# A change to a kernel

A Trainium2 kernel in raw Bass. Each change is traced through the code before it is run; then its result is given, and at the end why.

## The inputs

From the reference program:

~~~python
kernel_name = 'mk_decoder_preln_d1_seqx_r4_1f12a7'
~~~

The reference program's inputs, by name, type and shape:

~~~text
x: float32 [4, 1024, 256]
ctx_1024: float32 [4, 77, 256]
itok_BxS_1_4095: int32 [4, 1024]
L0_attn_in_proj_w: float32 [1024, 256]
L0_attn_conv_w: float32 [512, 1, 4]
L0_attn_x_proj_w: float32 [96, 512]
L0_attn_dt_proj_w: float32 [512, 64]
L0_attn_dt_proj_b: float32 [512]
L0_attn_A_log: float32 [512, 16]
L0_attn_D: float32 [512]
L0_attn_out_proj_w: float32 [256, 512]
L0_xattn_Wq: float32 [256, 256]
L0_xattn_bq: float32 [256]
L0_xattn_Wk: float32 [256, 256]
L0_xattn_bk: float32 [256]
L0_xattn_Wv: float32 [256, 256]
L0_xattn_bv: float32 [256]
L0_xattn_Wo: float32 [256, 256]
L0_xattn_bo: float32 [256]
L0_ffn_gate_w: float32 [8, 256]
L0_ffn_gate_up_w: float32 [8, 2048, 256]
L0_ffn_down_w: float32 [8, 256, 1024]
~~~

## The kernel

This version passes the check below. Parts that the changes do not touch are left out, as marked.

~~~python
import numpy as np
import concourse.bass as bass
from concourse import mybir
from collections import namedtuple
from contextlib import ExitStack
F32, BF16, I32, U32 = mybir.dt.float32, mybir.dt.bfloat16, mybir.dt.int32, mybir.dt.uint32
ACT = mybir.ActivationFunctionType
ALU = mybir.AluOpType
AXX = mybir.AxisListType.X
P = 128
BANK = 512
EPS = 1e-5
EXP_LIMIT = 30.0
EXP_LN = "natural_log_exp_and_others"
# ... lines 15 to 21 stand in the diff
        ("m_bxT", 6144), ("m_a_ring", 3072), ("m_delta1", 2048), ("m_uT1", 2048), ("m_c_bc", 8192),
        ("m_h_ring", 4096), ("m_xc", 2048), ("m_hc_ring", 4096), ("m_zT0", 2048), ("m_zT1", 2048), ("m_ygT", 2048),
        ("m_w_x", 512), ("m_w_dt", 512), ("m_xd_rows", 512), ("m_x_res", 1024), ("m_w_out", 1024), ("m_diag", 512),
        ("m_ident", 128), ("m_wconv", 16), ("m_negA", 64), ("m_dvec", 8), ("m_xd_bias", 8), ("m_stats", 24),
        ("m_mv", 8), ("m_rstd", 8), ("m_nmean", 8), ("m_tail", 16), ("m_tail_sum", 16), ("m_tail_tmp", 16),
        ("m_bT", 128), ("m_carry", 64),]
ATTENTION_MAP = {
    "m_w_in": [
# ... lines 30 to 39 left out
    "m_bxT": [
        ("t_xn", 1024), ("t_xnT", 1024), ("t_q", 1024), ("t_q_rot", 1024), ("t_rope_a", 512), ("t_rope_b", 512),
        ("t_xn2T", 1024),],
    "m_a_ring": [
# ... lines 44 to 51 left out
        ("t_xn2s", 2048),],
    "m_zT1": [
        ("t_xa2", 1024), ("t_xa3", 1024), ("t_xa4", 1024),],
    "m_w_x": [
# ... lines 56 to 67 stand in the diff
            at_name += width
    return found, at
# ... lines 70 to 77 stand in the diff
    R = dtproj_w.shape[0]
    KD = DM // P
    KE = ED // P
    CT = BANK
    TI = CT // P
    HALVES = T // CT
    NCH = NB * HALVES
    STEPS = N * KE
    TOTAL = NCH * STEPS
# ... lines 87 to 90 left out
    G = 4
    NG = N // G
    xv = x.rearrange("b (c i p) d -> (b c) p i d", p=P, i=TI)
    x1v = x1.rearrange("b (c i p) d -> (b c) p i d", p=P, i=TI)
# ... lines 95 to 105 stand in the diff
        w_out = place("m_w_out", [P, KE, DM])
        wconv = place("m_wconv", [P, KE, KC])
        negA = place("m_negA", [P, KE, N])
        dvec = place("m_dvec", [P, KE])
# ... lines 110 to 129 left out
        bxT = place("m_bxT", [P, BXT, TI, ED])
        a_ring = place("m_a_ring", [P, A_RING, CT])
        h_ring = place("m_h_ring", [P, 2, KE, CT])
        hc_ring = place("m_hc_ring", [P, HC, 2, CT])
# ... lines 134 to 140 stand in the diff
        blank, blanked, diag_ready = sem("m_blank"), sem("m_blanked"), sem("m_diag_ready")
        negA_ready = sem("m_negA_ready")
        ln_step, log_done, rstd_ready, xn_ready = sem("m_ln_step"), sem("m_log_done"), sem("m_rstd_ready"), sem("m_xn_ready")
        xt_done, in_done, z_done = sem("m_xt_done"), sem("m_in_done"), sem("m_z_done")
# ... lines 145 to 169 left out
        def bank(kind, c, i=0):
            return ps[:, J + bank_of[kind][i], :]
# ... lines 172 to 175 left out
        def slots(body, attend):
            for h in range(-2, NCH + 1):
                for s in range(STEPS):
                    body(h, s, STEPS * h + s, 0 <= h + 1 < NCH, 0 <= h < NCH, h - 1 >= 0)
                    for g in ATTEND_AT.get((h - NCH, s), ()):
                        attend(g)
            for g in range(0, parts.last):
# ... lines 183 to 196 left out
        block = ctx.enter_context(nc.Block())
        @block.sync
        def _(sp):
            sp.dma_start(x_in[:], xv[0]).then_inc(x_loaded, 16)
            sp.dma_start(ident[:], ident_c).then_inc(w_in_loaded, 16)
            sp.dma_start(w_in[:], in_w.rearrange("(c p) e -> p c e", p=P)).then_inc(w_in_loaded, 16)
            xw = xproj_w.rearrange("(c p) f -> p c f", p=P)
            for dst, src in [(wconv[:], conv_w.rearrange("(c p) k -> p c k", p=P)),
# ... lines 205 to 207 left out
                             (w_dt[0:R, :], dtproj_w), (w_dt[R:R + 1, :], dtproj_b),
                             (negA[:], a_log.rearrange("(c p) n -> p c n", p=P)), (dvec[:], d_vec),
                             (w_out[:], out_w.rearrange("(c p) d -> p c d", p=P))]:
                sp.dma_start(dst, src).then_inc(consts, 16)
            def c_rows(h):
                return c_rows_dram[(h + 1) // HALVES, :, ((h + 1) % HALVES) * CT:((h + 1) % HALVES + 1) * CT]
            def load_c(h, g):
                if h >= 0:
                    sp.wait_ge(hc_done, (STEPS * h + (g + 1) * G * KE) // 2)
# ... lines 217 to 219 left out
            for h in range(-1, NCH + 1):
# ... lines 221 to 224 left out
                if h == NCH - 1:
# ... lines 226 to 228 left out
                    sp.wait_ge(a_ready, STEPS * (NCH - 1))
                    sp.wait_ge(bxT_ready, STEPS * (NCH - 1))
                    sp.wait_ge(x1_stored, 16 * 2)
                    parts.load_constants(sp)
# ... lines 233 to 251 left out
        def _(pool):
# ... lines 253 to 256 left out
            p.memset(xd_bias[ONE_ROW:ONE_ROW + 1, :], 1.0).then_inc(blanked, 1)
            pool.wait_ge(blanked, 1)
# ... lines 259 to 285 left out
            def slot(h, s, at, has_p, has_s, has_e):
# ... lines 287 to 292 left out
                if has_p:
                    if c == 0 and s == 0:
                        pool.wait_ge(consts, N_CONST)
# ... lines 296 to 313 left out
        def _(act):
# ... lines 315 to 326 left out
            def scale_u(k):
                c, n, i = k // STEPS, k % STEPS // KE, k % KE
                row = k // KE
# ... lines 330 to 333 left out
                if i == 0 and row >= BXT:
                    act.wait_ge(bx_done, KE * (row - BXT) + KE)
# ... lines 336 to 343 left out
            def slot(h, s, at, has_p, has_s, has_e):
# ... lines 345 to 354 left out
                if has_p:
# ... lines 356 to 359 left out
                    if c == 0 and s == XT_AT[1] + 1:
                        act.wait_ge(consts, N_CONST)
# ... lines 362 to 390 left out
                if has_p:
                    if s == XP_AT + KE:
                        if c == 0:
                            act.wait_ge(blanked, 1)
# ... lines 395 to 409 left out
                    for e in range(KE):
                        if s == UT_AT[e] + 1:
                            if e == 0 and c >= 2:
                                act.wait_ge(bxT_ready, STEPS * (c - 1))
# ... lines 414 to 418 left out
        def _(dve):
            v = nc.vector
            def scan(k):
                c, n, e = k // STEPS, k % STEPS // KE, k % KE
                row = k // KE
# ... lines 424 to 453 left out
            def slot(h, s, at, has_p, has_s, has_e):
# ... lines 455 to 471 left out
                if has_e and s in GATE_AT:
                    dve.wait_ge(y_done, STEPS * h)
                    dve.wait_ge(z_silu, h)
                    for i in (0, 1) if s == GATE_AT[0] else (2, 3):
                        z = zT[(h - 1) % 2][:, i, :]
                        v.tensor_tensor(z, ps[:, Y + i, :], z, ALU.mult).then_inc(gated, 1)
                if has_p:
                    if c == 0 and s == 0:
                        dve.wait_ge(consts, N_CONST)
# ... lines 481 to 489 left out
                    for e in range(KE):
                        if s == DT_AT[e] + 1:
                            dve.wait_ge(dt_done, KE * c + e + 1)
                            if c >= 2:
                                dve.wait_ge(a_ready, STEPS * (c - 1))
# ... lines 495 to 510 left out
        def _(pe):
# ... lines 512 to 520 left out
            def bx(k):
                row, e = k // KE, k % KE
                if e == 0:
                    pe.wait_ge(bxT_ready, TI * row + TI)
# ... lines 525 to 537 left out
            def d_term(c, e):
                if c == 0 and e == 0:
                    pe.wait_ge(diag_ready, KE)
                for i in range(TI):
                    last = t.matmul(ps[:, Y + i, e * P:(e + 1) * P], xc[:, e, i * P:(i + 1) * P], diag[:, e, :],
                                    start=False, stop=False, skip_group_check=True)
                last.then_inc(d_done, 1)
            def slot(h, s, at, has_p, has_s, has_e):
                c = h + 1
                if 0 <= at + 1 < TOTAL:
                    bx(at + 1)
                if has_s or (h == NCH and s < LAG):
                    base = STEPS * h
# ... lines 551 to 562 left out
                if has_p:
                    if c == 0 and s == XP_AT:
                        pe.wait_ge(consts, N_CONST)
# ... lines 566 to 628 left out
            turn = parts.pe_program(pe)
            def attend(g):
                if g == ATTEND_AT[0, 6][0]:
                    pe.wait_ge(scan_done, TOTAL)
                if g == -1:
                    pe.wait_ge(gated, TI * NCH)
                if g == 0:
                    for n in range(2):
# ... lines 637 to 643 stand in the diff
    NH, HD, E = 16, 16, gate_w.shape[1]
    HP = NH // 2
    KD = DM // P
    CH = BANK
    TI = CH // P
    NC = NBR * T // CH
# ... lines 650 to 652 left out
    UNITS = v_mask_c.shape[1]
# ... lines 654 to 663 left out
    NT = NC * TI
    HT = 2 * TI
    TOTAL = HT * NC
    HALVES = 2 * NC
    FIRST, LAST = -2 * HT, TOTAL + 2 * HT + 1
    P_RING, T_RING = 3, 3
    START, ANGLES = -HT, -HT - 3
    x1c = x1.rearrange("b (c i p) d -> (b c) p i d", p=P, i=TI)
    xn2c = xn2.rearrange("(c i p) d -> c p i d", i=TI, p=P)
    x2c = x2.rearrange("b (c i p) d -> (b c) p i d", p=P, i=TI)
    X_RING = 5
    xa = [place(f"t_xa{n}", [P, TI, DM]) for n in range(X_RING)]
    wq_sb, wk_sb, wv_sb, wo_sb = (place(f"t_{n}", [P, KD, DM]) for n in ("wq", "wk", "wv", "wo"))
    bq_bc, bv_bc, bo_bc = (place(f"t_{n}", [P, DM]) for n in ("bq", "bv", "bo"))
# ... lines 678 to 682 left out
    pos_i, pos_f = place("t_pos_i", [P, NC * TI], I32), place("t_pos_f", [P, NC * TI])
    ang, turns, sin_t, cos_t, tmp_t = (place(f"t_trig{i}", [P, NC * TI, HD // 2]) for i in range(5))
# ... lines 685 to 695 left out
    route, rec = place("t_route", [P, 3 * E + E * TI]), place("t_rec", [P, NT, 2, 2])
# ... lines 697 to 700 left out
    pos_f32, pos_u = place("t_pos_f32", [P, 2, TI]), place("t_pos_u", [P, 2, 2, TI], U32)
    steps = place("t_steps", [1, 2, STEPS])
    count_i, tiles_i, pairs_i = (place(f"t_{n}", [1, E], I32) for n in ("count_i", "tiles_i", "pairs_i"))
    tiles, pairs, pstart, pend, send, hop1, hop2, dp = (
        place(f"t_{n}", [1, E]) for n in ("tiles", "pairs", "pstart", "pend", "send", "hop1", "hop2", "dp"))
    full = place("t_full", [1, E + 1])
    passed, hops = place("t_passed", [1, STEPS, E]), place("t_hops", [1, STEPS, E])
    eid, first = place("t_eid", [1, STEPS]), place("t_first", [1, STEPS])
    S_BANK, J_BANK, O_BANK, T_BANK = 0, 4, 5, 6
    angle_consts, k_consts, consts = sem("t_angle_consts"), sem("t_k_consts"), sem("t_consts")
# ... lines 711 to 720 left out
    s_done, max_done, exp_done = sem("t_s_done"), sem("t_max_done"), sem("t_exp_done")
# ... lines 722 to 724 left out
    rk_done, rstep, placed, scattered = sem("t_rk_done"), sem("t_rstep"), sem("t_placed"), [sem("t_scattered0"), sem("t_scattered1")]
    blanked, zeroed, tabled = sem("t_blanked"), sem("t_zeroed"), sem("t_tabled")
# ... lines 727 to 730 left out
    jobs_at = [[("XT", 0, 1), ("XT", 1, 1)], [("Q", 0, 1)], [("Q", 1, 1), ("NT", 0, -2)], [("NT", 1, -2)],
               [("LG", 0, -2)], [("OUT", 0, -1)], [("OUT", 1, -1), ("QT", 0, 1)],
               [("QT", 1, 1), ("RK", 0, -2)]]
    def jobs(g):
        return [(kind, g // HT + ahead, i) for kind, i, ahead in jobs_at[g % HT] if 0 <= g // HT + ahead < NC]
    nth = {job: n for n, job in enumerate(job for g in range(FIRST, LAST) for job in jobs(g))}
# ... lines 737 to 747 left out
    def scores_of(g):
        two = ps[:, S_BANK + 2 * (g % 2):S_BANK + 2 * (g % 2) + 2, 0:HM]
        return two.rearrange("p a (h m) -> p a h m", m=M)
    job_bank = ps[:, J_BANK, :]
    def load_x(sp, c):
        if c:
            sp.wait_ge(x_loaded, 16 * c)
        sp.dma_start(xa[c % X_RING][:], x1c[c]).then_inc(x_loaded, 16)
    def load_constants(sp):
        load_x(sp, 0)
        for loaded, pairs in (
                (angle_consts, [(pos_i[:], pos), (inv_freq[:], inv_freq_c)]),
                (k_consts, [(ctx_rep[:, c, :, r * M:(r + 1) * M],
                             ctx_t[c * P:(c + 1) * P, :].rearrange("p (b m) -> p b m", m=M))
                            for c in range(KD) for r in range(REP)] +
                 [(wk_sb[:], wk.rearrange("(c p) e -> p c e", p=P)), (bk_col[:], bk), (mask[:], head_mask_c)]),
                (consts, [(wv_sb[:], wv.rearrange("(c p) e -> p c e", p=P)),
                          (bv_bc[:], bv.unsqueeze(0).to_broadcast([P, DM])), (v_mask[:], v_mask_c),
                          (wq_sb[:], wq.rearrange("(c p) e -> p c e", p=P)),
                          (bq_bc[:], bq.unsqueeze(0).to_broadcast([P, DM])),
                          (wo_sb[:], wo.rearrange("(c p) e -> p c e", p=P)),
                          (gw_sb[:], gate_w.rearrange("(c p) e -> p c e", p=P)),
                          (bo_bc[:], bo.unsqueeze(0).to_broadcast([P, DM])),
# ... lines 771 to 773 left out
        sp.dma_start(slots.rearrange("(p j) d -> p (j d)", p=P), blank_c).then_inc(blanked, 16)
        load_x(sp, 1)
    def keep_chunks(sp):
        for c in range(2, X_RING):
            load_x(sp, c)
        sp.wait_ge(zeroed, 1)
# ... lines 780 to 785 stand in the diff
            if c:
                sp.wait_ge(xn2_kept, 16 * c)
            sp.dma_start(xn2c[c], xn2s[:, c % 2, :, :]).then_inc(xn2_kept, 16)
# ... lines 789 to 799 stand in the diff
            for u in range(UNITS):
                pool.wait_ge(v_evac, (b * UNITS + u) // 2 + 1)
                v = v_all[:, b, u, :].rearrange("p (a h d) -> p a h d", a=2, d=HD)
# ... lines 803 to 828 left out
        def scatter(c):
            pool.wait_ge(placed, c + 1)
            if c == 0:
                pool.wait_ge(blanked, 16 * 3)
            for k in range(2):
                for i in range(TI):
                    nc.gpsimd.indirect_dma_start(
                        out=slots, out_offset=bass.IndirectOffsetOnAxis(ap=pos_u[:, c % 2, k, i:i + 1], axis=0),
                        in_=rec[:, c * TI + i, k, :], in_offset=None).then_inc(scattered[c % 2], 16)
        def slot(g):
            c, q = g // HT, g % HT
            if g == START:
                nc.gpsimd.memset(zero_rows[:], 0.0).then_inc(zeroed, 1)
                pool.wait_ge(consts, N_CONST)
            if g == -2:
                mask_values(0)
            if 0 <= g - 1 < TOTAL:
                normalise(g - 1)
            if 0 <= c + 1 < NC and q in (3, 4, 5):
                for k in (2 * (q - 3), 2 * (q - 3) + 1):
                    rope(c + 1, k)
            if 0 <= c < NC and q == 1:
                pool.wait_ge(xn_ready, TI * c + TI)
                tt(xa[c % X_RING][:], xa[c % X_RING][:], bo_bc[:].unsqueeze(1).to_broadcast([P, TI, DM]),
# ... lines 853 to 855 left out
            if q == 0 and 0 <= c - 3 < NC:
                scatter(c - 3)
        return slot
    def act_program(act):
# ... lines 860 to 875 left out
        def turned(h, u):
# ... lines 877 to 880 left out
            a.activation(pT[0:n, k % T_RING, :], ps[0:n, T_BANK + k % 2, :], ACT.Copy).then_inc(tr_evac, 1)
        def head_out(h):
# ... lines 883 to 885 left out
            a.activation(oT[:, h // 2 % 2, h % 2, :], ps[:, O_BANK, :], ACT.Copy).then_inc(o_evac, 1)
        def keys_and_angles():
            act.wait_ge(k_consts, N_K)
            for c in range(KD):
                act.wait_ge(k_done, c + 1)
                a.activation(kT[:, c, :], ps[:, O_BANK, 0:NBR * M], ACT.Identity,
# ... lines 892 to 897 left out
        def slot(g):
# ... lines 899 to 907 left out
            for kind, k, i in jobs(g):
# ... lines 909 to 913 left out
                if kind == "QT":
                    act.wait_ge(qt_done, KD * k + i + 1)
                    if k >= 2:
                        act.wait_ge(s_done, HT * (k - 2) + HT)
# ... lines 918 to 931 left out
    def dve_program(dve):
# ... lines 933 to 962 left out
        def measure(c, i, st, chain):
            v.bn_stats(st[:, i, :], xa[c % X_RING][:, i, :]).then_inc(chain, 1)
# ... lines 965 to 982 left out
        def maxima(g):
            dve.wait_ge(s_done, g + 1)
# ... lines 985 to 1025 left out
        def place(c):
            dve.wait_ge(rk_done, c + 1)
            v.tensor_tensor(base[:, c % 2, :], job_bank[:, E * TI:E * TI + E],
                            base[:, (c + 1) % 2, :] if c else index_cap, ALU.add)
            then(v.tensor_tensor(where[:], job_bank[:, 0:E * TI].rearrange("p (e i) -> p e i", e=E),
                                 over_i(base[:, (c + 1) % 2, :] if c else index_cap), ALU.add))
            then(v.tensor_tensor(at[:], one[:], where[:].unsqueeze(1).to_broadcast([P, 2, E, TI]), ALU.mult))
            v.sem_inc(emptied, 1)
            then(v.reduce_sum(pos_f32[:], at[:].rearrange("p k e i -> p k i e"), AXX))
            if c >= 2:
                dve.wait_ge(scattered[c % 2], 16 * 2 * TI * (c // 2))
            v.tensor_copy(pos_u[:, c % 2, :, :], pos_f32[:]).then_inc(placed, 1)
        def list_steps():
            last = base[0:1, (NC + 1) % 2, :]
# ... lines 1040 to 1044 left out
            then(v.tensor_copy(tiles[:], tiles_i[:]))
# ... lines 1046 to 1049 left out
            then(v.tensor_scalar(pstart[:], pstart[:], float(PAIRS), None, ALU.min))
            then(v.tensor_scalar(pend[:], pend[:], float(PAIRS), None, ALU.min))
            then(v.memset(full[:, E:E + 1], 0.0))
            then(v.tensor_tensor(full[:, 0:E], pend[:], pstart[:], ALU.subtract))
            then(v.scalar_tensor_tensor(out=tiles[:], in0=full[:, 0:E], scalar=-2.0, in1=tiles[:],
                                        op0=ALU.mult, op1=ALU.add))
            then(v.tensor_tensor_scan(send[:], ones, tiles[:], 0.0, ALU.mult, ALU.add))
            then(v.tensor_scalar(hop1[:], full[:, 0:E], -2.0 * P, float(CAP), ALU.mult, ALU.add))
            then(v.tensor_scalar(hop2[:], tiles[:], -float(P), float(CAP), ALU.mult, ALU.add))
            then(v.tensor_tensor(dp[:], full[:, 1:E + 1], full[:, 0:E], ALU.subtract))
            then(v.scalar_tensor_tensor(out=hop2[:], in0=dp[:], scalar=2.0 * P, in1=hop2[:], op0=ALU.mult, op1=ALU.add))
            for lo, n, ends, hop in ((0, PAIRS, pend, hop1), (PAIRS, SINGLES, send, hop2)):
                wide = [1, n, E]
                then(v.tensor_tensor(passed[:, lo:lo + n, :], steps[:, 0, lo:lo + n].unsqueeze(2).to_broadcast(wide),
                                     ends[:].unsqueeze(1).to_broadcast(wide), ALU.is_ge))
                then(v.tensor_tensor(hops[:, lo:lo + n, :], passed[:, lo:lo + n, :],
                                     hop[:].unsqueeze(1).to_broadcast(wide), ALU.mult))
            then(v.reduce_sum(eid[:], passed[:], AXX))
            then(v.reduce_sum(first[:], hops[:], AXX))
            then(v.tensor_tensor(first[:], first[:], steps[:, 1, :], ALU.add))
# ... lines 1070 to 1077 stand in the diff
            if g == ANGLES:
                angles()
            if g == START:
                dve.wait_ge(consts, N_CONST)
            if g == START + 1:
                key_blocks()
            if 0 <= g - 1 < TOTAL:
                recip(g - 1)
            if 0 <= g + 1 < TOTAL:
                maxima(g + 1)
            for kind, k, i in jobs(g):
# ... lines 1089 to 1094 left out
                if kind == "OUT":
                    dve.wait_ge(out_done, 2 * k + i + 1)
                    dve.wait_ge(bo_added, k + 1)
                    x = xa[k % X_RING][:, 2 * i:2 * i + 2, :]
# ... lines 1099 to 1106 left out
            if q == 7 and 0 <= c - 1 < NC:
# ... lines 1108 to 1111 left out
            if q in (4, 5) and 0 <= c - 2 < NC:
                choose(c - 2, q - 4)
            if q == 7 and 0 <= c - 2 < NC:
                share_out(c - 2)
                place(c - 2)
            if q == 1 and 0 <= c - 2 < NC:
# ... lines 1118 to 1121 left out
            if 0 <= c + 2 < NC:
# ... lines 1123 to 1136 left out
    def pe_program(pe):
        t = nc.tensor
        def keys():
            pe.wait_ge(k_consts, N_K)
            for c in range(KD):
                if c:
                    pe.wait_ge(k_evac, c)
                for n in range(KD):
                    last = t.matmul(ps[:, O_BANK, 0:NBR * M], wk_sb[:, n, c * P:(c + 1) * P], ctx_rep[:, n, :, 0:M],
                                    start=(n == 0), stop=(n == KD - 1))
                last.then_inc(k_done, 1)
        def values(f):
            if f == 0:
                pe.wait_ge(k_evac, KD)
                pe.wait_ge(consts, N_CONST)
            else:
                pe.wait_ge(v_evac, f)
            for i in range(2):
                b, u = (2 * f + i) // UNITS, (2 * f + i) % UNITS
                for n in range(KD):
                    last = t.matmul(ps[:, O_BANK, i * DM:(i + 1) * DM],
# ... lines 1158 to 1160 left out
        def turned(src, done):
            for i in range(TI):
                last = t.transpose(job_bank[:, i * P:(i + 1) * P], src(i), ident[:])
# ... lines 1164 to 1171 left out
        def job(kind, c, i):
# ... lines 1173 to 1186 left out
            if kind == "NT":
                pe.wait_ge(xn2_ready, TI * c + TI)
                turned(lambda j: xn2s[:, c % 2, j, i * P:(i + 1) * P], nt_done)
            if kind == "LG":
                wait_emptied(pe, "NT", c, 1)
# ... lines 1192 to 1204 left out
        def scores(g):
# ... lines 1206 to 1210 left out
            for n in range(2):
                last = t.matmul(ps[:, S_BANK + 2 * (g % 2) + n, 0:HM], qT[:, c % 2, hf, i * P:(i + 1) * P],
                                k_blk[:, hf, c // CB, n * HM:(n + 1) * HM], start=True, stop=True)
            last.then_inc(s_done, 1)
        def turn(h, u):
# ... lines 1216 to 1220 left out
            for i in range(TI):
                last = t.transpose(ps[0:n, T_BANK + k % 2, i * P:(i + 1) * P],
                                   probs[:, h % P_RING, i, u * P:u * P + n], ident[:])
            last.then_inc(tr_done, 1)
        def times_v(h, u):
# ... lines 1226 to 1234 left out
            t.matmul(ps[:, O_BANK, :], v_all[0:n, b, u, h % 2 * P:(h % 2 + 1) * P], pT[0:n, k % T_RING, :],
                     start=(u == 0), stop=(u == UNITS - 1)).then_inc(pv_done, 1)
        def slot(g):
            if g == -1:
                pe.wait_ge(k_blocks, KD * HP)
            if 0 <= g + 1 < TOTAL:
# ... lines 1241 to 1244 left out
            ahead = 1 if g < TOTAL else 0
# ... lines 1246 to 1252 left out
                keys()
            for f in range(V_FILLS):
                if g == VALUES_AT[f]:
# ... lines 1256 to 1300 stand in the diff
        y_done, y_ready, added = sem("e_y_done"), sem("e_y_ready"), sem("e_added")
        def gu_bank(s, g, which):
# ... lines 1303 to 1349 stand in the diff
                        out=out, out_offset=bass.IndirectOffsetOnAxis(ap=who[:, tile:tile + 1], axis=0),
                        in_=y[:, s % 2, i, :], in_offset=None, compute_op=ALU.add).then_inc(added, 16)
            for s in range(X_RING - 1):
                gather(s)
            for s in range(STEPS):
                if s + X_RING - 1 < STEPS:
                    gather(s + X_RING - 1)
                scatter(s)
# ... lines 1358 to 1364 stand in the diff
                                     ACT.Copy).then_inc(xT_ready, 1)
            def gelu(s, g):
                k = first_group[s] + g
                act.wait_ge(gu_done, k + 1)
                if k >= 2:
                    act.wait_ge(h_ready, k - 1)
                nc.scalar.activation(gact[:, k % 2, :], gu_bank(s, g, 0), ACT.Gelu).then_inc(g_ready, 1)
            turn_x(0)
            for s in range(STEPS):
                gelu(s, 0)
                if s + 1 < STEPS:
# ... lines 1376 to 1379 left out
        def _(dve):
            def times_up(s, g):
                k = first_group[s] + g
# ... lines 1383 to 1385 left out
                n = chunks_of[s]
                nc.vector.tensor_tensor(h_out(s, g), gact[:, k % 2, :].rearrange("p (f t) -> p f t", f=n),
                                        gu_bank(s, g, 1).rearrange("p (f t) -> p f t", f=n),
                                        ALU.mult).then_inc(h_ready, 1)
# ... lines 1390 to 1397 stand in the diff
            for s in range(STEPS):
                times_up(s, 0)
                if s:
                    weigh(s - 1)
                for g in range(1, groups_of[s]):
                    times_up(s, g)
            weigh(STEPS - 1)
# ... lines 1405 to 1413 stand in the diff
                for c in range(KD):
                    for i in range(n):
                        last = t.transpose(ps[:, X_BANK, (c * n + i) * P:(c * n + i + 1) * P],
                                           xg[:, s % X_RING, i, c * P:(c + 1) * P], ident[:])
# ... lines 1418 to 1424 stand in the diff
                    for which in range(2):
# ... lines 1426 to 1432 stand in the diff
                e = pe.value_load(tables[0:1, 0, s:s + 1], min_val=0, max_val=E - 1)
                pe.wait_ge(w2_loaded, pe.value_load(tables[0:1, 2, s:s + 1], min_val=16, max_val=16 * E))
# ... lines 1435 to 1441 stand in the diff
                                        start=(f == 0), stop=(f == KF - 1))
                last.then_inc(y_done, 1)
            turn_x(0)
            for s in range(STEPS):
                pe.wait_ge(w1_loaded[s % W1_RING], 16 * KD * (s // W1_RING + 1))
# ... lines 1447 to 1450 left out
                if s + 1 < STEPS:
# ... lines 1452 to 1454 left out
            down(STEPS - 1)
def decoder_layer(nc, a, out):
    NB, T, DM = a["x"].shape
    N = a["a_log"].shape[1]
    NTOK = NB * T
    E, F2 = a["gate_up_w"].shape[0], a["gate_up_w"].shape[2]
    NT = NTOK // P
    c_rows = nc.dram_tensor("c_rows", (NB, N, T), F32).ap()
    x1 = nc.dram_tensor("x1", (NB, T, DM), F32).ap()
# ... lines 1464 to 1478 stand in the diff
    i = {k: np.asarray(v) for k, v in inputs.items()}
    B, T, D = i["x"].shape
    ED, _, KC = i["L0_attn_conv_w"].shape
    N = i["L0_attn_A_log"].shape[1]
    E = i["L0_ffn_gate_w"].shape[0]
    HD = 16
    NTOK = B * T
    NT = NTOK // P
# ... lines 1487 to 1489 left out
    M = i["ctx_1024"].shape[1]
    G = -(-(P // HD) * M // P)
    v_rows = (np.arange(G) * P + np.arange(P)[:, None]) // M
    arrays = dict(
        x=i["x"], in_w=i["L0_attn_in_proj_w"].T, conv_w=i["L0_attn_conv_w"][:, 0, :], xproj_w=i["L0_attn_x_proj_w"].T,
        dtproj_w=i["L0_attn_dt_proj_w"].T, dtproj_b=i["L0_attn_dt_proj_b"].reshape(1, ED),
        a_log=i["L0_attn_A_log"], d_vec=i["L0_attn_D"].reshape(ED // P, P).T, out_w=i["L0_attn_out_proj_w"].T,
        ident=np.eye(P, dtype=f32),
        ctx_t=i["ctx_1024"].reshape(-1, D).T, pos=i["itok_BxS_1_4095"].reshape(NT, P).T,
        wq=i["L0_xattn_Wq"].T, wk=i["L0_xattn_Wk"].T, wv=i["L0_xattn_Wv"].T, wo=i["L0_xattn_Wo"].T,
        bq=i["L0_xattn_bq"], bk=i["L0_xattn_bk"].reshape(D // P, P).T, bv=i["L0_xattn_bv"], bo=i["L0_xattn_bo"],
# ... lines 1501 to 1505 left out
        rec=np.stack([np.arange(NTOK).reshape(NT, P).T.repeat(2, 1).reshape(P, NT, 2), np.zeros((P, NT, 2))], 3).astype(f32),
        blank=np.stack([NTOK + np.arange(NSLOTS) % P, np.zeros(NSLOTS)], 1).astype(f32).reshape(P, -1),
        steps=np.stack([np.append(np.arange(PAIRS), np.arange(SINGLES)),
                        np.append(2 * P * np.arange(PAIRS), P * np.arange(SINGLES))]).astype(f32)[None],
        gate_up_w=i["L0_ffn_gate_up_w"].transpose(0, 2, 1), down_w=i["L0_ffn_down_w"].transpose(0, 2, 1),
    )
    arrays = {k: np.ascontiguousarray(v) for k, v in arrays.items()}
    nc = bacc.Bacc("TRN2", target_bir_lowering=False, num_devices=1)
    aps = {k: nc.dram_tensor(f"in_{k}", v.shape, mybir.dt.from_np(v.dtype), kind="ExternalInput").ap()
           for k, v in arrays.items()}
    out = nc.dram_tensor("out_0", (NTOK + P, D), F32, kind="ExternalOutput").ap()
    decoder_layer(nc, aps, out)
    r = run_bass_kernel_spmd(nc, [{f"in_{k}": v for k, v in arrays.items()}], core_ids=[0])
    return r.results[0]["out_0"][0:NTOK].reshape(B, T, D)
~~~

## The check

Each version is built for the chip and then run in the instruction-level simulator with its race detector on. The run must end, and the outputs must be finite and agree with the reference within bounds. A version can fail by a data race, a semaphore race, a deadlock, NaN or inf, wrong values, a read of memory that it has not written, or a refusal by the build. The simulator fills memory that was never written with NaN and refuses most reads of bytes that still belong to an earlier tile.

## Change 1, to the kernel above

~~~diff
--- before.py
+++ after.py
@@ -15,7 +15,8 @@
 SILU = "silu_and_others"
 PAIRS, SINGLES = 31, 9
 STEPS = PAIRS + SINGLES
-W1_RING = 6
+W1_RING, W1_AHEAD = 6, 2
+M_RING, M_AHEAD = 8, 4
 NSLOTS = 8 * 4096 + 2 * P * 40
 STATE_MAP = [
         ("m_w_in", 2048), ("m_x_in", 1024), ("m_xnT", 1024), ("m_u", 2048), ("m_delta0", 2048), ("m_uT0", 2048),
@@ -56,12 +57,21 @@
         ("t_rank_w", 256), ("t_zero_rows", 256), ("t_steps", 80), ("t_passed", 320), ("t_hops", 320), ("t_eid", 40),
         ("t_first", 40),],
 }
+EXPERTS_MAP = {
+    "m_w_in": [
+        ("e_w1_2", 4096), ("e_w1_3", 4096), ("e_xg", 2048),],
+    "m_bxT": [
+        ("e_w1_0", 4096), ("e_xT", 1024), ("e_gact", 1024),],
+    "m_a_ring": [
+        ("e_w1_1", 4096), ("e_w2", 16384), ("e_w1_4", 4096), ("e_w1_5", 4096), ("e_hT", 4096), ("e_y", 1024),
+        ("e_meta", 144), ("e_who", 72),],
+}
 def offsets():
     found, at = {}, 0
     for name, width in STATE_MAP:
         found[name] = at
         at += width
-    for under, names in ATTENTION_MAP.items():
+    for under, names in [*ATTENTION_MAP.items(), *EXPERTS_MAP.items()]:
         at_name = found[under]
         for name, width in names:
             found[name] = at_name
@@ -70,8 +80,9 @@
 MAP, ARENA = offsets()
 ATTEND_AT = {(-1, 60): range(-16, -9), (0, 0): (-9,), (0, 6): (-8,), (0, 21): (-7,), (0, 22): (-6,), (0, 23): (-5,),
              (0, 24): (-4,), (0, 51): (-3,), (0, 53): (-2,), (0, 55): (-1,)}
+Weights = namedtuple("Weights", "w1 w2 meta w1_loaded w2_loaded meta_loaded load_w1 load_w2 load_meta")
 Parts = namedtuple("Parts", "load_constants keep_chunks pool_program act_program dve_program pe_program first last")
-def mamba_phase(nc, x, in_w, conv_w, xproj_w, dtproj_w, dtproj_b, a_log, d_vec, out_w, ident_c, c_rows_dram, x1, attention):
+def mamba_phase(nc, place, ident, x, in_w, conv_w, xproj_w, dtproj_w, dtproj_b, a_log, d_vec, out_w, ident_c, c_rows_dram, x1, attention):
     NB, T, DM = x.shape
     ED, KC = conv_w.shape
     N = a_log.shape[1]
@@ -95,11 +106,6 @@
     with ExitStack() as ctx:
         def sem(name):
             return ctx.enter_context(nc.semaphore(name))
-        start = -(-nc.sbuf_base // 32) * 32
-        ctx.enter_context(nc.sbuf_tensor("arena", [P, ARENA], F32))
-        def place(name, shape, dt=F32):
-            return nc.alloc_sbuf_tensor_at(name, shape, dt, offset=start + 4 * MAP[name])
-        ident = place("m_ident", [P, P])
         w_in = place("m_w_in", [P, KD, 2 * ED])
         w_x = place("m_w_x", [P, KE, P])
         w_dt = place("m_w_dt", [R + 1, ED])
@@ -134,7 +140,7 @@
         carry = place("m_carry", [P, N, KE])
         c_bc = place("m_c_bc", [P, N, CT])
         ps = ctx.enter_context(nc.psum_tensor("m_ps", [P, 8, BANK], F32))
-        parts = attention(place, sem, ident, ps)
+        parts = attention(sem, ident, ps)
         Y, BX, J = 0, 4, 6
         x_loaded, w_in_loaded, consts = sem("m_x_loaded"), sem("m_w_in_loaded"), sem("m_consts")
         res_loaded, x1_stored = sem("m_res_loaded"), sem("m_x1_stored")
@@ -637,7 +643,7 @@
                         pe.wait_ge(emptied[n], fills[n])
                 turn(g)
             slots(slot, attend)
-def attention_parts(nc, place, sem, ident, ps, x1, ctx_t, pos, wq, wk, wv, wo, bq, bk, bv, bo, head_mask_c, v_mask_c,
+def attention_parts(nc, place, weights, sem, ident, ps, x1, ctx_t, pos, wq, wk, wv, wo, bq, bk, bv, bo, head_mask_c, v_mask_c,
                     inv_freq_c, gate_w, rank_c, route_c, rec_c, blank_c, steps_c, x2, xn2, spare, slots, tables):
     NBR, T, DM = x1.shape
     M = ctx_t.shape[1] // NBR
@@ -780,6 +786,9 @@
         for rows in spare:
             sp.dma_start(rows, zero_rows[:]).then_inc(blanked, 16)
         for c in range(NC):
+            if c == NC - 1:
+                sp.wait_ge(s_done, TOTAL)
+                weights.load_w2(sp, 0)
             wait_emptied(sp, "OUT", c, 1)
             sp.dma_start(x2c[c], xa[c % X_RING][:]).then_inc(x2_stored, 16)
             sp.wait_ge(xn2_ready, TI * c + TI)
@@ -789,11 +798,16 @@
             if c + X_RING < NC:
                 sp.wait_ge(x2_stored, 16 * (c + 1))
                 load_x(sp, c + X_RING)
+        sp.wait_ge(tabled, 3)
+        for r in range(W1_AHEAD):
+            weights.load_w1(sp, r)
+        sp.wait_ge(blanked, 16 * 3)
+        for n in range(2):
+            sp.wait_ge(scattered[n], 16 * NT)
+        for r in range(M_AHEAD):
+            weights.load_meta(sp, r)
         sp.wait_ge(x2_stored, 16 * NC)
         sp.wait_ge(xn2_kept, 16 * NC)
-        for n in range(2):
-            sp.wait_ge(scattered[n], 16 * NT)
-        sp.wait_ge(blanked, 16 * 3)
     def pool_program(pool):
         tt = nc.gpsimd.tensor_tensor
         def mask_values(b):
@@ -1070,8 +1084,8 @@
             then(v.tensor_scalar(full[:, 0:1], full[:, 0:1], 2.0 * P, None, ALU.mult))
             then(v.tensor_scalar(first[:, PAIRS:STEPS], first[:, PAIRS:STEPS], full[:, 0:1], None, ALU.add))
             then(v.tensor_scalar(eid[:], eid[:], float(E - 1), None, ALU.min))
-            v.tensor_copy(tables[:, 0, :], eid[:])
-            v.tensor_copy(tables[:, 1, :], first[:])
+            v.tensor_copy(tables[:, 0, :], eid[:]).then_inc(tabled, 1)
+            v.tensor_copy(tables[:, 1, :], first[:]).then_inc(tabled, 1)
             v.tensor_scalar(tables[:, 2, :], eid[:], 16.0, 16.0, ALU.mult, ALU.add).then_inc(tabled, 1)
         def slot(g):
             c, q = g // HT, g % HT
@@ -1256,45 +1270,57 @@
                     values(f)
         return slot
     return Parts(load_constants, keep_chunks, pool_program, act_program, dve_program, pe_program, FIRST, LAST)
-def load_w1(sp, s, tables, gate_up_w, w1, w1_loaded):
-    E, D = gate_up_w.shape[0], gate_up_w.shape[1]
-    e = sp.value_load(tables[0:1, 0, s:s + 1], min_val=0, max_val=E - 1)
-    for c in range(D // P):
-        sp.dma_start(w1[:, s % W1_RING, c, :],
-                     gate_up_w[bass.ds(e, 1), c * P:(c + 1) * P, :].rearrange("a p f -> (a p) f")).then_inc(w1_loaded[s % W1_RING], 16)
-def experts_phase(nc, xn2, slots, tables, gate_up_w, down_w, ident_c, out):
+def tiles_of(s):
+    return (2 * s, 2 * s + 1) if s < PAIRS else (PAIRS + s,)
+def expert_weights(place, sem, tables, slots, gate_up_w, down_w):
     E, D, F2 = gate_up_w.shape
-    F = F2 // 2
-    KD, KF = D // P, F // P
-    X_RING, M_RING, M_AHEAD = 4, 8, 4
+    KD, KF = D // P, F2 // 2 // P
     NSLOT = slots.shape[0]
-    tiles_of = [(2 * k, 2 * k + 1) for k in range(PAIRS)] + [(2 * PAIRS + k,) for k in range(SINGLES)]
-    TILES = tiles_of[-1][-1] + 1
-    chunks_of = [KF // 4 if len(tiles) == 2 else KF // 2 for tiles in tiles_of]
+    w1 = [place(f"e_w1_{n}", [P, KD, F2]) for n in range(W1_RING)]
+    w2 = place("e_w2", [P, E, KF, D])
+    meta = place("e_meta", [P, 2 * PAIRS + SINGLES, 2])
+    w1_loaded = [sem(f"e_w1_loaded{i}") for i in range(W1_RING)]
+    w2_loaded = sem("e_w2_loaded")
+    meta_loaded = [sem(f"e_meta_loaded{i}") for i in range(M_RING)]
+    def load_w1(sp, s):
+        e = sp.value_load(tables[0:1, 0, s:s + 1], min_val=0, max_val=E - 1)
+        for c in range(KD):
+            sp.dma_start(w1[s % W1_RING][:, c, :], gate_up_w[bass.ds(e, 1), c * P:(c + 1) * P, :].rearrange(
+                "a p f -> (a p) f")).then_inc(w1_loaded[s % W1_RING], 16)
+    def load_w2(sp, e):
+        if e:
+            sp.wait_ge(w2_loaded, 16 * e)
+        sp.dma_start(w2[:, e, :, :], down_w[e].rearrange("(c p) d -> p c d", p=P)).then_inc(w2_loaded, 16)
+    def load_meta(sp, s):
+        row = sp.value_load(tables[0:1, 1, s:s + 1], min_val=0, max_val=NSLOT - 2 * P)
+        n, lo = len(tiles_of(s)), tiles_of(s)[0]
+        sp.dma_start(meta[:, lo:lo + n, :], slots[bass.ds(row, n * P), :].rearrange("(i p) d -> p i d", p=P)) \
+            .then_inc(meta_loaded[s % M_RING], 16)
+    return Weights(w1, w2, meta, w1_loaded, w2_loaded, meta_loaded, load_w1, load_w2, load_meta)
+def experts_phase(nc, place, ident, weights, xn2, tables, out):
+    w1, w2, meta = weights.w1, weights.w2, weights.meta
+    w1_loaded, w2_loaded, meta_loaded = weights.w1_loaded, weights.w2_loaded, weights.meta_loaded
+    _, E, KF, D = w2.shape
+    F = KF * P
+    KD = D // P
+    X_RING = 4
+    TILES = 2 * PAIRS + SINGLES
+    chunks_of = [KF // 4 if len(tiles_of(s)) == 2 else KF // 2 for s in range(STEPS)]
     groups_of = [KF // n for n in chunks_of]
     first_group = [sum(groups_of[:s]) for s in range(STEPS + 1)]
-    loads_of = [sum(len(tiles_of[r]) for r in range(s % X_RING, s + 1, X_RING)) for s in range(STEPS)]
+    loads_of = [sum(len(tiles_of(r)) for r in range(s % X_RING, s + 1, X_RING)) for s in range(STEPS)]
     with ExitStack() as ctx:
-        def sb(name, shape, dt=F32):
-            return ctx.enter_context(nc.sbuf_tensor(name, shape, dt))
         def sem(name):
             return ctx.enter_context(nc.semaphore(name))
-        w1 = sb("e_w1", [P, W1_RING, KD, F2])
-        w2 = sb("e_w2", [P, E, KF, D])
-        meta = sb("e_meta", [P, TILES, 2])
-        who = sb("e_who", [P, TILES], U32)
-        ident = sb("e_ident", [P, P])
-        xg = sb("e_xg", [P, X_RING, 2, D])
-        xT = sb("e_xT", [P, 2, KD, 2 * P])
-        gact = sb("e_gact", [P, 2, BANK])
-        hT = sb("e_hT", [P, 2, KF, 2 * P])
-        y = sb("e_y", [P, 2, 2, D])
+        who = place("e_who", [P, TILES], U32)
+        xg = place("e_xg", [P, X_RING, 2, D])
+        xT = place("e_xT", [P, 2, KD, 2 * P])
+        gact = place("e_gact", [P, 2, BANK])
+        hT = place("e_hT", [P, 2, KF, 2 * P])
+        y = place("e_y", [P, 2, 2, D])
         ps = ctx.enter_context(nc.psum_tensor("e_ps", [P, 8, BANK], F32))
         Y_BANK, X_BANK = 4, 6
-        consts = sem("e_consts")
-        w1_loaded = [sem(f"e_w1_loaded{i}") for i in range(W1_RING)]
-        w2_loaded, who_ready = sem("e_w2_loaded"), sem("e_who_ready")
-        meta_loaded = [sem(f"e_meta_loaded{i}") for i in range(M_RING)]
+        who_ready = sem("e_who_ready")
         x_loaded = [sem(f"e_x_loaded{i}") for i in range(X_RING)]
         x_turned, xT_ready = sem("e_x_turned"), sem("e_xT_ready")
         gu_done, g_ready, h_ready = sem("e_gu_done"), sem("e_g_ready"), sem("e_h_ready")
@@ -1303,47 +1329,36 @@
             return ps[:, 2 * ((first_group[s] + g) % 2) + which, :]
         def h_out(s, g):
             n = chunks_of[s]
-            return hT[:, s % 2, g * n:(g + 1) * n, 0:len(tiles_of[s]) * P]
+            return hT[:, s % 2, g * n:(g + 1) * n, 0:len(tiles_of(s)) * P]
         block = ctx.enter_context(nc.Block())
         @block.sync
         def _(sp):
-            def load_meta(s):
-                row = sp.value_load(tables[0:1, 1, s:s + 1], min_val=0, max_val=NSLOT - 2 * P)
-                n = len(tiles_of[s])
-                lo = tiles_of[s][0]
-                sp.dma_start(meta[:, lo:lo + n, :], slots[bass.ds(row, n * P), :].rearrange("(i p) d -> p i d", p=P)) \
-                    .then_inc(meta_loaded[s % M_RING], 16)
             for s in range(STEPS):
-                if s >= W1_RING:
-                    sp.wait_ge(gu_done, first_group[s - W1_RING + 1])
-                load_w1(sp, s, tables, gate_up_w, w1, w1_loaded)
-                if s == 0:
-                    for r in range(M_AHEAD):
-                        load_meta(r)
-                if s < E:
-                    if s:
-                        sp.wait_ge(w2_loaded, 16 * s)
-                    sp.dma_start(w2[:, s, :, :], down_w[s].rearrange("(c p) d -> p c d", p=P)).then_inc(w2_loaded, 16)
+                if s >= W1_AHEAD:
+                    if s >= W1_RING:
+                        sp.wait_ge(gu_done, first_group[s - W1_RING + 1])
+                    weights.load_w1(sp, s)
+                if 0 < s < E:
+                    weights.load_w2(sp, s)
                 if s + M_AHEAD < STEPS:
-                    load_meta(s + M_AHEAD)
+                    weights.load_meta(sp, s + M_AHEAD)
             sp.wait_ge(added, 16 * TILES)
         @block.gpsimd
         def _(pool):
-            nc.gpsimd.dma_start(ident[:], ident_c).then_inc(consts, 16)
             def gather(s):
                 if s >= X_RING:
                     pool.wait_ge(x_turned, s - X_RING + 1)
                 pool.wait_ge(meta_loaded[s % M_RING], 16 * (s // M_RING + 1))
-                lo, n = tiles_of[s][0], len(tiles_of[s])
+                lo, n = tiles_of(s)[0], len(tiles_of(s))
                 nc.gpsimd.tensor_copy(who[:, lo:lo + n], meta[:, lo:lo + n, 0]).then_inc(who_ready, 1)
                 pool.wait_ge(who_ready, s + 1)
-                for i, tile in enumerate(tiles_of[s]):
+                for i, tile in enumerate(tiles_of(s)):
                     nc.gpsimd.indirect_dma_start(
                         out=xg[:, s % X_RING, i, :], out_offset=None, in_=xn2,
                         in_offset=bass.IndirectOffsetOnAxis(ap=who[:, tile:tile + 1], axis=0)).then_inc(x_loaded[s % X_RING], 16)
             def scatter(s):
                 pool.wait_ge(y_ready, s + 1)
-                for i, tile in enumerate(tiles_of[s]):
+                for i, tile in enumerate(tiles_of(s)):
                     if tile:
                         pool.wait_ge(added, 16 * tile)
                     nc.gpsimd.indirect_dma_start(
@@ -1358,7 +1373,7 @@
         @block.scalar
         def _(act):
             def turn_x(s):
-                n = len(tiles_of[s]) * P
+                n = len(tiles_of(s)) * P
                 act.wait_ge(x_turned, s + 1)
                 nc.scalar.activation(xT[:, s % 2, :, 0:n],
                                      ps[:, X_BANK, 0:KD * n].rearrange("p (c t) -> p c t", c=KD),
@@ -1390,8 +1405,8 @@
             def weigh(s):
                 dve.wait_ge(y_done, s + 1)
                 if s >= 2:
-                    dve.wait_ge(added, 16 * (tiles_of[s - 2][-1] + 1))
-                for i, tile in enumerate(tiles_of[s]):
+                    dve.wait_ge(added, 16 * (tiles_of(s - 2)[-1] + 1))
+                for i, tile in enumerate(tiles_of(s)):
                     last = nc.vector.tensor_scalar(y[:, s % 2, i, :], ps[:, Y_BANK + s % 2, i * D:(i + 1) * D],
                                                    meta[:, tile, 1:2], None, ALU.mult)
                 last.then_inc(y_ready, 1)
@@ -1405,9 +1420,8 @@
         @block.tensor
         def _(pe):
             t = nc.tensor
-            pe.wait_ge(consts, 16)
             def turn_x(s):
-                n = len(tiles_of[s])
+                n = len(tiles_of(s))
                 pe.wait_ge(x_loaded[s % X_RING], 16 * loads_of[s])
                 if s:
                     pe.wait_ge(xT_ready, s)
@@ -1418,7 +1432,7 @@
                 last.then_inc(x_turned, 1)
             def gate_up(s, g):
                 k = first_group[s] + g
-                n, wide = chunks_of[s], len(tiles_of[s]) * P
+                n, wide = chunks_of[s], len(tiles_of(s)) * P
                 if k >= 2:
                     pe.wait_ge(h_ready, k - 1)
                 for f in range(n):
@@ -1426,7 +1440,7 @@
                         lo = which * F + (g * n + f) * P
                         for c in range(KD):
                             last = t.matmul(gu_bank(s, g, which)[:, f * wide:(f + 1) * wide],
-                                            w1[:, s % W1_RING, c, lo:lo + P],
+                                            w1[s % W1_RING][:, c, lo:lo + P],
                                             xT[:, s % 2, c, 0:wide], start=(c == 0), stop=(c == KD - 1))
                 last.then_inc(gu_done, 1)
             def down(s):
@@ -1435,7 +1449,7 @@
                 pe.wait_ge(h_ready, first_group[s + 1])
                 if s >= 2:
                     pe.wait_ge(y_ready, s - 1)
-                for i in range(len(tiles_of[s])):
+                for i in range(len(tiles_of(s))):
                     for f in range(KF):
                         last = t.matmul(ps[:, Y_BANK + s % 2, i * D:(i + 1) * D], hT[:, s % 2, f, i * P:(i + 1) * P],
                                         w2[:, bass.ds(e, 1), f, :].rearrange("p a n -> p (a n)"),
@@ -1464,15 +1478,24 @@
     xn2 = nc.dram_tensor("xn2", (NTOK + P, DM), F32).ap()
     slots = nc.dram_tensor("slots", (NSLOTS, 2), F32).ap()
     x2 = out[0:NTOK, :].rearrange("(b t) d -> b t d", b=NB)
-    with nc.sbuf_tensor("tables", [1, 3, STEPS], I32) as tables:
-        def attention(place, sem, ident, ps):
-            return attention_parts(nc, place, sem, ident, ps, x1, a["ctx_t"], a["pos"], a["wq"], a["wk"], a["wv"], a["wo"],
+    with ExitStack() as ctx:
+        tables = ctx.enter_context(nc.sbuf_tensor("tables", [1, 3, STEPS], I32))
+        start = -(-nc.sbuf_base // 32) * 32
+        ctx.enter_context(nc.sbuf_tensor("arena", [P, ARENA], F32))
+        def place(name, shape, dt=F32):
+            return nc.alloc_sbuf_tensor_at(name, shape, dt, offset=start + 4 * MAP[name])
+        def sem(name):
+            return ctx.enter_context(nc.semaphore(name))
+        ident = place("m_ident", [P, P])
+        weights = expert_weights(place, sem, tables, slots, a["gate_up_w"], a["down_w"])
+        def attention(sem, ident, ps):
+            return attention_parts(nc, place, weights, sem, ident, ps, x1, a["ctx_t"], a["pos"], a["wq"], a["wk"], a["wv"], a["wo"],
                                    a["bq"], a["bk"], a["bv"], a["bo"], a["head_mask"], a["v_mask"], a["inv_freq"],
                                    a["gate_w"], a["rank_w"], a["route"], a["rec"], a["blank"], a["steps"], x2,
                                    xn2[0:NTOK, :], (xn2[NTOK:NTOK + P, :], out[NTOK:NTOK + P, :]), slots, tables)
-        mamba_phase(nc, a["x"], a["in_w"], a["conv_w"], a["xproj_w"], a["dtproj_w"], a["dtproj_b"], a["a_log"],
+        mamba_phase(nc, place, ident, a["x"], a["in_w"], a["conv_w"], a["xproj_w"], a["dtproj_w"], a["dtproj_b"], a["a_log"],
                     a["d_vec"], a["out_w"], a["ident"], c_rows, x1, attention)
-        experts_phase(nc, xn2, slots, tables, a["gate_up_w"], a["down_w"], a["ident"], out)
+        experts_phase(nc, place, ident, weights, xn2, tables, out)
 def kernel(**inputs):
     import concourse.bacc as bacc
     from concourse.bass_utils import run_bass_kernel_spmd
~~~

### Trace

1. Hunks in order.
 - Constants: `W1_AHEAD` = 2, `M_RING, M_AHEAD` = 8, 4 at module level.
 - `EXPERTS_MAP` lays the e_ buffers over the arena, and `offsets()` walks it.
 - `Weights` tuple; `mamba_phase` takes `place` and `ident`.
 - `attention_parts` takes `weights`.
 - `keep_chunks` issues w2 of expert 0, w1 of steps 0 and 1, and meta of steps 0 to 3, with waits on `s_done`, `tabled`, `blanked`, `scattered`.
 - `list_steps` raises `tabled` three times.
 - `tiles_of` becomes a function; `expert_weights` owns 6+1+8 semaphores and w1, w2, meta.
 - `experts_phase` drops its own ident, its load and its wait; its sync program skips what was issued early.
 - `decoder_layer` owns tables, arena and weights.

2. Sizes. `x_in` is 1024 words for 4 tiles, so DM = 256 and KD = 2. `e_w1_n` [P, 2, F2] at 4096 gives F2 = 2048, KF = 8. w2 is 8*8*256 = 16384. xg is 4*2*256 = 2048, xT 2*2*256 = 1024, gact 1024, hT 2*8*256 = 4096, y 1024. TILES = 62+9 = 71, so meta needs 142 of 144 and who 71 of 72. All widths hold.

3. Offsets in words. w_in 0, x_in 2048, xnT 3072, u 4096, delta0 6144, uT0 8192, bxT 10240, a_ring 16384, delta1 19456, uT1 21504, c_bc 23552, h_ring 31744, xc 35840, hc_ring 37888, zT0 41984, zT1 44032, ygT 46080, w_x 48128, w_dt 48640, xd_rows 49152, x_res 49664, w_out 50688, diag 51712, ident 52224.
 Under m_w_in: 4096+4096+2048 = 10240, ending exactly at bxT. Under m_bxT: 6144, ending exactly at a_ring. Under m_a_ring: w1_1 16384, w2 20480, w1_4 36864, w1_5 40960, hT 45056, y 49152, meta 50176, who 50320, end 50392. No e_ buffer meets another, and none reaches ident at 52224. The arena does not grow, and the separate expert tensors no longer exist, so there is no space question.

4. Is ident intact and loaded in the expert phase? It is loaded in the first phase by `sp.dma_start(ident[:], ident_c).then_inc(w_in_loaded, 16)`. The printed attention tenants of m_w_x run 48128 to 49440, so they do not reach it. PE already used it for transposes in the first block. The removed `pe.wait_ge(consts, 16)` went with the removed DMA and guarded nothing else.

5. Can `sp.wait_ge(s_done, TOTAL)` at c = NC-1 deadlock? `blank` and `NSLOTS` imply 4096 tokens: NC = 8, TOTAL = 64. At c = 7 the queue has already issued every `load_x` (the last is chunk 7, in iteration c = 2) and the stores and keeps of chunks 0 to 6. Scores of chunk 7 need x of chunk 7, q, k and ring slots freed by earlier stores, all issued. The wait is met.

6. What does w2 expert 0 overwrite? Words 20480 to 22528. The attention tenants there are in left-out lines (44 to 51). `s_done` at 64 retires readers of qT and `k_blk`. The width of `k_blk` is 2 halves * 4 batches * 2*HM, which for a context of 77 is 4928 words; where it lies is not shown. It stays open as a hidden-layout risk. The mamba tenants (delta1, uT1) are long dead.

7. w1_0 covers 10240 to 14336: t_xn, t_xnT, t_q, t_q_rot. Gate: `sp.wait_ge(tabled, 3)`. `tabled` follows `place(7)`, which waits `rk_done` of 8, and RK comes after all Q, QT and LG jobs on PE. So q, xn and xnT of chunk 7 have no reader left. The rope buffers and xn2T, at 14336 up, are touched only by e_xT and e_gact in the second block.

8. w1_1 covers 16384 to 20480; its tenants are left out. Which DMA reads may still run? The last keep of xn2s and the last x2 stores, since `x2_stored` and `xn2_kept` are now waited after the w1 loads. The key that xn2s stands under is left out, so its place is not shown; xa2 to xa4 lie at 44032 and up. xa0 and xa1 are not shown. `scatter(7)` on the pool may also still read `rec` and `pos_u`; these too are unseen. No printed line makes any of them collide.

9. Meta goes to 50176 to 50318, over m_x_res. Attention tenants printed end at 49440, and x_res was last used before x1 was stored, which chunk 7 was read from. The DRAM side: `load_meta` reads `slots` after `blanked` 48 and `scattered[n]` 16*32 = 512 each. Each parity gets 4 chunks * 8 scatters * 16 = 512. Every slot write has landed.

10. Tables. `value_load` by the sync engine in the first block reads rows 0 and 1. All three writers increment `tabled` by 1, so 3 requires all three; no subset can satisfy it. The earlier version had only the third increment, and the added `sp.wait_ge(tabled, 3)` closes the cross-engine read. Another wait on `tabled` is not printed.

11. Counts across the phases. w1: steps 0 and 1 in the first block, then `s >= W1_AHEAD` loads 2 to 39; at s = 6 it waits `gu_done`. PE waits 32 on slot 0 for step 0 and 64 for step 6. w2: expert 0 early, then s = 1 waits 16, up to s = 7 waiting 112. Meta: 0 to 3 early, s = 0 loads 4, s = 35 loads 39. Each is loaded once. The semaphores are in the outer stack, so they keep their values.

12. Is a meta semaphore reused too soon? Step 8's load on slot 0 is issued at s = 4, after `w2_loaded` 64, whose DMA was issued after meta 0. In the old order w2 of s = 3 was likewise later than meta 0. The new order issues meta 0 an entire block earlier, so it only widens the gap. The Trainium skill's DMA page warns that issue order is not completion order, so this rests on the wait for `w2_loaded` 64 rather than on issue order alone.

13. In-flight DMAs at the end of block one: w1_0, w1_1, w2_0 and meta. Their destinations are touched in block two only behind `w1_loaded`, `w2_loaded` and `meta_loaded`. Steps 2 and 3 write 0 to 8192 after the block ends; xa stores and xn2 keeps are waited at the end by `x2_stored` 128 and `xn2_kept` 128.

14. `tiles_of(31)` = (62,), the old value; step 39 gives 70. `w1[s % W1_RING][:, c, lo:lo + P]` has the same shape as before. Fifteen semaphores now coexist with those of the first phase; the visible names suggest a total under the 256 on the core, of which some are reserved.

15. Weighing: no printed line fails. The riskiest new access is the early w1/w2 write over attention buffers, closed by `tabled` 3 for the printed tenants and by `s_done` only if the unseen layout has q/k data at 20480. A data race there is the main alternative. The forecast is a pass.

Verdict before the run: it passes the check (chance of passing: 80 in 100).

### Result

The version passed the check.

## Why change 1 passed

A near version read memory that it had not written, or went out of bounds:

~~~text
RuntimeError: Attempt to read data for sbuf tensor e_ident_17599 (id: 138) accessed memory that's potentially conflicting with
  - m_ident_57 (line 1490, 
~~~

From that version to this one:

~~~diff
--- before.py
+++ after.py
@@ -66,6 +66,4 @@
         ("e_w1_1", 4096), ("e_w2", 16384), ("e_w1_4", 4096), ("e_w1_5", 4096), ("e_hT", 4096), ("e_y", 1024),
         ("e_meta", 144), ("e_who", 72),],
-    "m_ident": [
-        ("e_ident", 128),],
 }
 def offsets():
@@ -85,5 +83,5 @@
 Weights = namedtuple("Weights", "w1 w2 meta w1_loaded w2_loaded meta_loaded load_w1 load_w2 load_meta")
 Parts = namedtuple("Parts", "load_constants keep_chunks pool_program act_program dve_program pe_program first last")
-def mamba_phase(nc, place, x, in_w, conv_w, xproj_w, dtproj_w, dtproj_b, a_log, d_vec, out_w, ident_c, c_rows_dram, x1, attention):
+def mamba_phase(nc, place, ident, x, in_w, conv_w, xproj_w, dtproj_w, dtproj_b, a_log, d_vec, out_w, ident_c, c_rows_dram, x1, attention):
     NB, T, DM = x.shape
     ED, KC = conv_w.shape
@@ -109,5 +107,4 @@
         def sem(name):
             return ctx.enter_context(nc.semaphore(name))
-        ident = place("m_ident", [P, P])
         w_in = place("m_w_in", [P, KD, 2 * ED])
         w_x = place("m_w_x", [P, KE, P])
@@ -1301,5 +1298,5 @@
             .then_inc(meta_loaded[s % M_RING], 16)
     return Weights(w1, w2, meta, w1_loaded, w2_loaded, meta_loaded, load_w1, load_w2, load_meta)
-def experts_phase(nc, place, weights, xn2, tables, out):
+def experts_phase(nc, place, ident, weights, xn2, tables, out):
     w1, w2, meta = weights.w1, weights.w2, weights.meta
     w1_loaded, w2_loaded, meta_loaded = weights.w1_loaded, weights.w2_loaded, weights.meta_loaded
@@ -1317,5 +1314,4 @@
             return ctx.enter_context(nc.semaphore(name))
         who = place("e_who", [P, TILES], U32)
-        ident = place("e_ident", [P, P])
         xg = place("e_xg", [P, X_RING, 2, D])
         xT = place("e_xT", [P, 2, KD, 2 * P])
@@ -1491,4 +1487,5 @@
         def sem(name):
             return ctx.enter_context(nc.semaphore(name))
+        ident = place("m_ident", [P, P])
         weights = expert_weights(place, sem, tables, slots, a["gate_up_w"], a["down_w"])
         def attention(sem, ident, ps):
@@ -1497,7 +1494,7 @@
                                    a["gate_w"], a["rank_w"], a["route"], a["rec"], a["blank"], a["steps"], x2,
                                    xn2[0:NTOK, :], (xn2[NTOK:NTOK + P, :], out[NTOK:NTOK + P, :]), slots, tables)
-        mamba_phase(nc, place, a["x"], a["in_w"], a["conv_w"], a["xproj_w"], a["dtproj_w"], a["dtproj_b"], a["a_log"],
+        mamba_phase(nc, place, ident, a["x"], a["in_w"], a["conv_w"], a["xproj_w"], a["dtproj_w"], a["dtproj_b"], a["a_log"],
                     a["d_vec"], a["out_w"], a["ident"], c_rows, x1, attention)
-        experts_phase(nc, place, weights, xn2, tables, out)
+        experts_phase(nc, place, ident, weights, xn2, tables, out)
 def kernel(**inputs):
     import concourse.bacc as bacc
~~~

The change moves the expert phase into the arena and drops its separate `ident` with its DMA and `pe.wait_ge(consts, 16)`. The expert transposes still read an identity matrix, so its bytes must be those loaded in the first block, under a name that the checker accepts. `ident = place("m_ident", [P, P])` now stands once in `decoder_layer` and the same handle goes to both phases. `sp.dma_start(ident[:], ident_c).then_inc(w_in_loaded, 16)` writes it, and its words 52224 to 52352 lie beyond the last expert buffer, which ends at 50392.

The near version placed `e_ident` over `m_ident` and wrote nothing under the new name. Its run stopped on a read of `e_ident_17599` conflicting with `m_ident_57`. The address was the same and the data was there, but the bytes still belonged to the earlier tensor. That ownership rule is the simulator's, shown by the message. On a chip the read would likely return the identity (not run).

The other placed buffers are written under their own names before being read. Early w1 waits on `sp.wait_ge(tabled, 3)`, early w2 on `sp.wait_ge(s_done, TOTAL)`, and meta on `blanked` and `scattered`. The pass is consistent with those gates; it proves nothing about timing on the chip.

The trace in hindsight. The forecast was right. Step 4 decided it: it found the load of `ident`, the untouched bytes and the harmless loss of the old wait. It did not state that the reader must use the same tensor name, which is what the near version broke. Step 6 left the place of `k_blk` open, and step 8 left the place of `t_xn2s`, and `xa0`, `xa1`, `rec` and `pos_u`, open; both rested on left-out lines. Step 15 carried that doubt. The pass shows that the checker met no conflict there in this run. Step 12 closed meta reuse on the wait for `w2_loaded` 64; the run reported no race, and the chip's timing is not run.

To carry over. When a later phase reuses data already in SBUF and its own load is removed, check that it reads through the same tensor that was written. In this simulator most reads through a second name at the same address, never written, are refused even when the bytes are right.
